# A change to a kernel

A Trainium2 kernel in Tile. Each change is traced through the code before it is run; then its result is given, and at the end why.

## The inputs

From the reference program:

~~~python
kernel_name = 'mk_conv_preact_d4_conv_nchw192_7a8d68'
~~~

The reference program's inputs, by name, type and shape:

~~~text
x: float32 [16, 192, 32, 32]
L0_conv_ln_w: float32 [192]
L0_conv_ln_b: float32 [192]
L0_conv_w_up: float32 [192, 768]
L0_conv_b_up: float32 [768]
L0_conv_conv_k: float32 [384, 4]
L0_conv_conv_b: float32 [384]
L0_conv_w_q: float32 [384, 384]
L0_conv_w_k: float32 [384, 384]
L0_conv_w_i: float32 [1152, 12]
L0_conv_b_i: float32 [12]
L0_conv_w_f: float32 [1152, 12]
L0_conv_b_f: float32 [12]
L0_conv_skip: float32 [384]
L0_conv_mh_w: float32 [384]
L0_conv_mh_b: float32 [384]
L0_conv_w_down: float32 [384, 192]
L0_conv_b_down: float32 [192]
L0_conv_w_lin: float32 [192, 192]
L0_conv_b_lin: float32 [192]
L0_conv_conv2_w: float32 [192, 192, 3, 3]
L0_conv_conv2_b: float32 [192]
L0_conv_bn_g: float32 [192]
L0_conv_bn_b: float32 [192]
L1_conv_preproj_w: float32 [6, 32]
L1_conv_preproj_b: float32 [6]
L1_conv_enc_w: float32 [2, 6, 3]
L1_conv_q_w: float32 [2, 6, 3]
L1_conv_k_w: float32 [2, 6, 3]
L1_conv_q_proj_w: float32 [4, 6]
L1_conv_q_proj_b: float32 [4]
L1_conv_k_proj_w: float32 [4, 6]
L1_conv_k_proj_b: float32 [4]
L1_conv_ln_gamma: float32 [4]
L1_conv_ln_beta: float32 [4]
L1_conv_raw_tau: float32 []
L1_conv_attn_gate: float32 []
L2_conv_w_off: float32 [18, 192, 3, 3]
L2_conv_b_off: float32 [18]
L2_conv_w_def: float32 [192, 1, 3, 3]
L3_conv_w_in: float32 [510, 192, 1, 1]
L3_conv_w_dw: float32 [1020, 1, 3, 3]
L3_conv_fft_w: float32 [510, 1, 1, 2, 2]
L3_conv_w_out: float32 [192, 510, 1, 1]
~~~

## The kernel

This version passes the check below. Parts that the changes do not touch are left out, as marked.

~~~python
import math
from contextlib import ExitStack
from types import SimpleNamespace
import numpy as np
import concourse.bass as bass
import concourse.tile as tile
from concourse import mybir
F32 = mybir.dt.float32
I32 = mybir.dt.int32
AF = mybir.ActivationFunctionType
ALU = mybir.AluOpType
AX = mybir.AxisListType
PSUM = bass.MemoryType.PSUM
ACT = {mybir.EngineType.Activation}
DRAM = bass.MemoryType.DRAM
HW = 1024
HS = 512
def groupstats(nc, pool, mm, cn, x):
    st = pool.tile([96, 2, 2, 6], F32, tag="gnst", name="gnst")
    mv = pool.tile([96, 2, 2], F32, tag="gnmv", name="gnmv")
    for k in range(2):
# ... lines 22 to 27 stand in the diff
    nc.vector.tensor_copy(gm, pg[:96, 0:2])
    dd = pool.tile([96, 2], F32, tag="gndd", name="gndd")
# ... lines 30 to 45 stand in the diff
V96 = {"bn_g": 0, "bn_b": 1}
V192 = {"ln_w": 0, "ln_b": 1, "b_lin": 2, "b_down": 3, "conv2_b": 4}
V128 = {"b_up": 0, "conv_k": 6, "conv_b": 18, "skip": 21, "mh_w": 24, "mh_b": 27}
def const_cols(nc, pool, cn, vals):
    t = pool.tile([128, len(vals)], F32, name="constcols")
    for j, (name, v) in enumerate(vals):
        nc.vector.memset(t[:, j:j + 1], v)
        setattr(cn, name, t[:, j:j + 1])
def load(nc, pool, ap, name, eng=None):
    t = pool.tile(list(ap.shape), F32, name=name)
    (eng or nc.sync).dma_start(t, ap)
    return t
def weave(streams):
    streams = [[s[2] if len(s) > 2 else 0.0, s[1], s[0]] for s in streams]
    while streams:
        s = min(streams, key=lambda s: s[0])
        try:
            s[0] += next(s[2]) / s[1]
        except StopIteration:
            streams.remove(s)
def phase_a(tc, d, ydram, stats, cn, nb):
    nc = tc.nc
    with ExitStack() as ctx:
        wp = ctx.enter_context(tc.tile_pool(name="a_w", bufs=1))
        pp = ctx.enter_context(tc.tile_pool(name="a_ps", bufs=3, space=PSUM))
        def mm(name="mm"):
            return pp.tile([128, 512], F32, tag="mm", name=name, bufs=3)
        se = pp.tile([128, 2, 2, 256], F32, tag="se", name="se", bufs=1)
        def ch(name="ch"):
            return pp.tile([128, 512], F32, tag="ch", name=name, bufs=3)
        dp = ctx.enter_context(tc.tile_pool(name="a_d", bufs=1, space=DRAM))
        gd = dp.tile([2 * nb, 4, 12, 128], F32, name="gd")
        sctx = ctx.enter_context(ExitStack())
        sp = sctx.enter_context(tc.tile_pool(name="a_s", bufs=1))
# ... lines 80 to 140 left out
        p1 = ctx.enter_context(tc.tile_pool(name="a_1", bufs=1))
        p2 = ctx.enter_context(tc.tile_pool(name="a_2", bufs=2))
# ... lines 143 to 172 left out
        def norm192(x):
# ... lines 174 to 186 left out
            gm = p2.tile([128, 2], F32, tag="gngm", name="gngm")
# ... lines 188 to 192 left out
            rs = p2.tile([128, 2], F32, tag="gnrs", name="gnrs")
# ... lines 194 to 211 left out
        def front(n, o):
# ... lines 213 to 221 left out
            xn = xs[b]
            sl = slice(hf * HS, (hf + 1) * HS)
            pm = mm("pmean")
# ... lines 225 to 227 left out
            pv = mm("pvar")
# ... lines 229 to 233 left out
            rs = t512("lnrs")
# ... lines 235 to 245 left out
            for ct in range(3):
# ... lines 247 to 251 left out
                nc.scalar.activation(cv, xin[:, ct, 0:HS], AF.Identity, bias=c128("conv_b", ct),
                                     scale=c128("conv_k", ct * 4))
# ... lines 254 to 267 left out
            gt = p1.tile([44, HS], F32, tag="gt", name="gt")
# ... lines 269 to 310 left out
            qT = p2.tile([128, 3, HS], F32, tag="qT", name="qT")
            kT = p2.tile([128, 3, HS], F32, tag="kT", name="kT")
# ... lines 313 to 337 left out
            for ct in range(3):
                nc.scalar.activation(xa[:, ct, :], xa[:, ct, :], AF.Identity, bias=c128("mh_b", ct),
                                     scale=c128("skip", ct))
            o.lin = lin
            o.hn, o.xin, o.ho, o.wtm, o.fcb, o.qT, o.kT = hn, xin, xa, wtm, fcb, qT, kT
        def quotients(c, num, ho):
            cs = slice(c * 128, (c + 1) * 128)
            den = p2.tile([128, 12], F32, tag="den", name="den")
# ... lines 346 to 362 left out
            ph = ch("ph")
# ... lines 364 to 396 left out
        def chunks(n, o):
            b, hf = n // 2, n % 2
            xin, ho, wtm, fcb, qT, kT = o.xin, o.ho, o.wtm, o.fcb, o.qT, o.kT
            if hf == 0:
                nc.vector.memset(cst, 0.0)
            for c in range(4):
# ... lines 403 to 426 left out
                num = p2.tile([128, 12, 33], F32, tag="num", name="num")
# ... lines 428 to 446 left out
                for ct in range(3):
# ... lines 448 to 454 left out
                    pt = p2.tile([128, 512], F32, tag="pt", name="pt")
# ... lines 456 to 458 left out
                    for h in range(4):
                        hh = ct * 4 + h
# ... lines 461 to 466 left out
                last = num
# ... lines 468 to 477 left out
        def conv(b):
            taps = [(0, 0), (0, 1), (0, 2), (1, 0), (1, 2)]
            assert late.made == b + 1
            for m in range(2):
# ... lines 482 to 488 left out
                for j in (1, 2, 0, 3):
                    pc = mm("pconv")[:, 0:n]
# ... lines 491 to 520 left out
        late = SimpleNamespace(todo=[7.2], made=0, convolved=0)
# ... lines 522 to 535 left out
        for hf in range(2):
# ... lines 537 to 552 left out
def circuits(tc, d, cn):
    nc = tc.nc
    with tc.tile_pool(name="q_1", bufs=1) as p1, tc.tile_pool(name="q_2", bufs=4) as p2:
# ... lines 556 to 596 left out
        def gate(st, i, g):
# ... lines 598 to 617 left out
        def cnot(st, i, j):
            new = fresh()
            if j == i + 1:
                def part(x, c_, t_):
# ... lines 622 to 624 left out
            else:
                def part(x, c_, t_):
# ... lines 627 to 642 left out
        nc.vector.tensor_copy(st[:, 1, :], cn.ident[0:64, 0:64])
# ... lines 644 to 650 left out
def phase_b(tc, d, out, ydram, stats, cn, nb):
    nc = tc.nc
    with ExitStack() as ctx:
        wp = ctx.enter_context(tc.tile_pool(name="b_w", bufs=1))
        p1 = ctx.enter_context(tc.tile_pool(name="b_1", bufs=1))
        p2 = ctx.enter_context(tc.tile_pool(name="b_2", bufs=2))
        dp = ctx.enter_context(tc.tile_pool(name="b_d", bufs=1, space=DRAM))
        pp = ctx.enter_context(tc.tile_pool(name="b_ps", bufs=2, space=PSUM))
        def big(name):
            return pp.tile([128, 1024], F32, tag="big", name=name, bufs=2)
        def mm(name):
            return pp.tile([128, 512], F32, tag="mm", name=name, bufs=2)
        def ps(tag):
            return pp.tile([128, 512], F32, tag=tag, name=tag, bufs=1)
        def sb(tag, bufs, n=HW):
            return lambda name: p2.tile([128, n], F32, tag=tag, name=name, bufs=bufs)
        v4, e4, u4 = sb("v4", 5), sb("e4", 3), sb("u4", 3)
# ... lines 668 to 674 stand in the diff
        preproj = load(nc, wp, d["preproj"], "preproj")
        rv = wp.tile([128, 16], F32, name="rv")
        nc.sync.dma_start(rv, d["rowvec"][0:1, 0:16].partition_broadcast(128).rearrange("q o n -> q (o n)"))
        def row(n):
            o, m = RV[n]
            return rv[:, o:o + m]
# ... lines 681 to 684 left out
        wdef = wp.tile([128, 9, 192], F32, name="wdef")
        nc.sync.dma_start(wdef.rearrange("p t c -> p (t c)"),
# ... lines 687 to 691 left out
        nc.vector.tensor_tensor(gridb, gridb, boff.unsqueeze(1).to_broadcast([128, 8, 18]), ALU.add)
# ... lines 693 to 698 left out
        nc.vector.scalar_tensor_tensor(wc, wc, -2.0, wb, ALU.mult, ALU.add)
        wout = wp.tile([128, 2, 2, 192], F32, name="wout")
        nc.sync.dma_start(wout, d["w_out"])
        win = wp.tile([96, 2, 512], F32, name="win")
        nc.sync.dma_start(win, d["w_in"].rearrange("(k p) a n -> p k (a n)", p=96))
        fft = wp.tile([128, 4, 2, 2], F32, name="fft")
# ... lines 705 to 709 left out
        amat = wp.tile([128, 2, 52], F32, name="amat")
# ... lines 711 to 718 left out
        nc.scalar.activation(tw[:, 3:4], tw[:, 2:3], AF.Ln)
        nc.vector.tensor_scalar(tw[:, 4:5], tw[:, 2:3], -1.0, 1e-30, ALU.add, ALU.max)
# ... lines 721 to 731 left out
        bnst = v4("bnst")[:96, 0:2 * nb * 12].rearrange("p (k b h s) -> p k b h s", k=2, b=nb, h=2)
        nc.sync.dma_start(bnst, stats.rearrange("(k p) b h s -> p k b h s", p=96))
# ... lines 734 to 738 left out
        nc.scalar.activation(bsc, bn[:, :, 1], AF.Ln, bias=cn.eps5[:96])
        nc.scalar.activation(bsc, bsc, AF.Exp, scale=-0.5)
        nc.vector.tensor_mul(bsc, bsc, v96[:, :, V96["bn_g"]])
        nc.vector.tensor_mul(bsh, bn[:, :, 0], bsc)
        nc.vector.tensor_sub(bsh, v96[:, :, V96["bn_b"]], bsh)
        xpad = p1.tile([96, 2, 34, 34], F32, name="xpad")
# ... lines 745 to 760 stand in the diff
        for i in range(2):
            t = dp.tile([1156, 768], F32, name=f"xg{i}")
            nc.sync.dma_start(t[0:4, :], zero[:4, 0:768])
# ... lines 764 to 769 stand in the diff
        left = [SimpleNamespace() for _ in range(nb)]
        done = [nb] + [0] * 4
        g = SimpleNamespace(**locals())
        def stream(i, work):
            for b in range(nb):
                assert done[i] > b
# ... lines 776 to 783 stand in the diff
    x = [v4("xb")[:96] for _ in range(2)]
    xn = [v4("y")[:96] for _ in range(2)]
    for k in range(2):
        nc.sync.dma_start(x[k], d["x"][b][k * 96:k * 96 + 96])
        nc.sync.dma_start(xn[k].rearrange("p (c n) -> p c n", c=2), g.ydram[b][k * 96:k * 96 + 96])
    yield 6.0
    for k in range(2):
        nc.scalar.activation(xn[k], xn[k], AF.Identity, bias=g.bsh[:, k:k + 1], scale=g.bsc[:, k:k + 1])
        nc.vector.scalar_tensor_tensor(xn[k], xn[k], 0.01, xn[k], ALU.mult, ALU.max)
# ... lines 793 to 800 stand in the diff
    for tt in range(8):
        for k in range(2):
            nc.tensor.matmul(pq[:, (tt * 2 + k) * 18:(tt * 2 + k) * 18 + 18],
                             xn[k][:, tt * 128:(tt + 1) * 128], g.preproj, start=True, stop=True)
    yield 10.0
    t1, t2 = v4("vec1"), v4("vec2")
    xq = t1[:, 0:288].rearrange("p (n q) -> p n q", q=6)
    nc.vector.tensor_tensor(xq, pq[:, 0:288].rearrange("p (n q) -> p n q", q=6),
                            row("preproj_b").unsqueeze(1).to_broadcast([128, 48, 6]), ALU.add)
    mu = p1.tile([128, 48], F32, tag="xqm", name="xqm")
    nc.vector.tensor_reduce(mu, xq, AX.X, ALU.add)
    nc.vector.tensor_scalar_mul(mu, mu, 1.0 / 6.0)
    nc.vector.tensor_tensor(xq, xq, mu.unsqueeze(2).to_broadcast([128, 48, 6]), ALU.subtract)
    sq = t2[:, 0:288].rearrange("p (n q) -> p n q", q=6)
    nc.vector.tensor_mul(sq, xq, xq)
    sd = p1.tile([128, 48], F32, tag="xqd", name="xqd")
    nc.vector.tensor_reduce(sd, sq, AX.X, ALU.add)
    nc.vector.tensor_scalar(sd, sd, 1.0 / 5.0, 1e-30, ALU.mult, ALU.max)
    nc.scalar.activation(sd, sd, AF.Ln)
    nc.scalar.activation(sd, sd, AF.Exp, scale=0.5)
    nc.vector.tensor_scalar_add(sd, sd, 1e-6)
    nc.vector.reciprocal(sd, sd)
    nc.vector.tensor_tensor(xq, xq, sd.unsqueeze(2).to_broadcast([128, 48, 6]), ALU.mult)
    cs = t1[:, 384:960].rearrange("p (g q c) -> p g q c", q=3, c=2)
    csv = cs.rearrange("p g q c -> p (g q) c")
    with g.tc.manual_schedule(engines=ACT):
        nc.scalar.preload_act_table_set("silu_and_others")
        nc.scalar.activation(xq, xq, AF.Tanh)
        nc.vector.scalar_tensor_tensor(sq, xq, -1.0, xq, ALU.mult, ALU.max)
        nc.scalar.activation(csv[:, :, 1], xq.rearrange("p n q -> p (n q)"), AF.Sin, scale=math.pi / 2)
        nc.scalar.activation(csv[:, :, 0], sq.rearrange("p n q -> p (n q)"), AF.Sin, scale=-math.pi / 2,
# ... lines 832 to 835 left out
    nc.vector.tensor_tensor(k4.rearrange("p g (a b) -> p g a b", a=2),
                            cs[:, :, 0, :].unsqueeze(3).to_broadcast([128, 96, 2, 2]),
                            cs[:, :, 1, :].unsqueeze(2).to_broadcast([128, 96, 2, 2]), ALU.mult)
    k8 = t2[:, 0:768].rearrange("p (n g a) -> p n g a", g=2, a=8)
    nc.vector.tensor_tensor(k8.rearrange("p n g (a b) -> p (n g) a b", b=2),
                            k4.unsqueeze(3).to_broadcast([128, 96, 4, 2]),
# ... lines 842 to 854 stand in the diff
            for j in range(4):
# ... lines 856 to 885 stand in the diff
    qk = p2.tile([128, 8, 2, 6, 4], F32, tag="qk", name="qk")
    for w in range(2):
        nc.scalar.activation(qk.rearrange("p (f j) w h d -> p f j w (h d)", f=2)[:, :, :, w, :],
                             pzt.rearrange("p (j w f c) -> p w f j c", j=4, w=2, f=2)[:, w, :, :, 0:24], AF.Identity)
    qf = qk.rearrange("p t w h d -> p (t w h) d")
    m4 = p1.tile([128, 96], F32, tag="m4", name="m4")
    nc.vector.tensor_reduce(m4, qf, AX.X, ALU.add)
    nc.vector.tensor_scalar_mul(m4, m4, 0.25)
    nc.vector.tensor_tensor(qf, qf, m4.unsqueeze(2).to_broadcast([128, 96, 4]), ALU.subtract)
    s4 = t2[:, 0:384].rearrange("p (n d) -> p n d", d=4)
    nc.vector.tensor_mul(s4, qf, qf)
    nc.vector.tensor_reduce(m4, s4, AX.X, ALU.add)
    nc.scalar.activation(m4, m4, AF.Ln, scale=0.25, bias=cn.eps5)
    nc.scalar.activation(m4, m4, AF.Exp, scale=-0.5)
    nc.vector.tensor_tensor(qf, qf, m4.unsqueeze(2).to_broadcast([128, 96, 4]), ALU.mult)
    nc.vector.tensor_tensor(qf, qf, row("gamma").unsqueeze(1).to_broadcast([128, 96, 4]), ALU.mult)
    nc.vector.tensor_tensor(qf, qf, row("beta").unsqueeze(1).to_broadcast([128, 96, 4]), ALU.add)
    kn = t2[:, 0:192].rearrange("p (t h d) -> p t h d", t=8, h=6)
    nc.vector.tensor_mul(kn, qk[:, :, 1], qk[:, :, 1])
    kr = p2.tile([128, 8, 6], F32, tag="kr", name="kr")
    nc.vector.tensor_reduce(kr, kn, AX.X, ALU.add)
# ... lines 907 to 949 stand in the diff
                pm = big("pmax").rearrange("p (h s) -> p h s", h=2)
                for hh in range(2):
                    r = slice(hh * 64, hh * 64 + 64)
                    nc.tensor.matmul(pm[:, hh, :], qT[r, tt * 128:(tt + 1) * 128], kT[r, hf * HS:(hf + 1) * HS],
# ... lines 954 to 1021 stand in the diff
        nc.sync.dma_start(dst, xt[q:])
    flat = xpad.rearrange("p k r w -> p k (r w)")
    for t2 in range(5):
        n = min(2, 9 - t2 * 2)
        pv = mm("pxt")
        for j in range(n):
            o = 4 + (t2 * 2 + j) * 128
            for k in range(2):
                nc.tensor.transpose(pv[:, (j * 2 + k) * 96:(j * 2 + k) * 96 + 96], flat[:, k, o:o + 128],
                                    cn.ident[:96, :96])
        xt = g.pairs("xt")
        nc.scalar.activation(xt[:, 0:n, :], pv[:, 0:n * 192].rearrange("p (t c) -> p t c", t=n), AF.Identity)
        for cr, sh in enumerate((0, 1, 34, 35)):
            if sh > 4 and t2 == 0:
                table(xt[:, 0:1, :], cr, 4 - sh, 0, 1, sh - 4)
                table(xt[:, 1:2, :], cr, 4 - sh, 1, 1, 0)
            else:
                table(xt[:, 0:n, :], cr, 4 - sh, t2 * 2, n, 0)
        yield 1.5
    po = mm("poffc")
    for t in range(9):
        dy, dx = t // 3, t % 3
        for k in range(2):
            for hf in range(2):
                q = (k * 2 + hf) * 32
                nc.tensor.matmul(po[q:q + 32, :], g.woff[:, k, t, :],
# ... lines 1048 to 1052 left out
    for j in range(4):
        nc.tensor.transpose(pf[:, j * 128:(j + 1) * 128], ot[:, j * 128:(j + 1) * 128], cn.ident)
# ... lines 1055 to 1058 left out
    nc.vector.tensor_tensor(posv, pfv[:, 0, :, :, 0:18], g.gridb.rearrange("p (f j) c -> p f j c", f=2), ALU.add)
    nc.vector.tensor_tensor(posv, pfv[:, 1, :, :, 0:18], posv, ALU.add)
# ... lines 1061 to 1069 left out
    nc.vector.tensor_scalar(t1, pos, -1.0, 1.0, ALU.mult, ALU.add)
    flv = fl.rearrange("p (n c) -> p n c", c=2)
    iv = p1.tile([128, n // 2], F32, tag="iv", name="iv")
    nc.vector.scalar_tensor_tensor(iv, flv[:, :, 0], 34.0, flv[:, :, 1], ALU.mult, ALU.add)
    ix = p2.tile([128, n // 2], I32, tag="ix", name="ix")
    nc.vector.tensor_scalar_add(ix, iv, 35.0)
    w4 = p2.tile([128, 4, n // 2], F32, tag="w4", name="w4")
    pv_ = pos.rearrange("p (n c) -> p n c", c=2)
    qv_ = t1.rearrange("p (n c) -> p n c", c=2)
    for cr in range(4):
# ... lines 1080 to 1132 stand in the diff
    nc.vector.tensor_sub(sv[1], xv[:, :, 0], xv[:, :, 1])
    hdt = u8("had2")[:96]
    hd = hdt.rearrange("p (i j k n) -> p i j k n", i=2, j=2, k=2)
    for j in range(2):
        rv_ = sv[j].rearrange("p (k y r w) -> p (k y) r w", k=2, r=2, w=16)
# ... lines 1138 to 1150 stand in the diff
            ph = g.big("phad").rearrange("p (i j n) -> p i j n", i=2, j=2)
            for f in range(4):
# ... lines 1153 to 1166 stand in the diff
        for o, op in enumerate((ALU.subtract, ALU.add)):
            for ab in range(2):
                nc.vector.tensor_tensor(oe[ab][:, o * HS:(o + 1) * HS], g.pad[:, ab, 0, 16:528], g.pad[:, ab, 1, 16:528], op)
        for o in range(2):
            for ab in range(2):
                v = col(oe[ab][:, o * HS:(o + 1) * HS])
                dst = col(g.pad[:, ab, 2 + o, 16:528])
                if o == 0:
                    nc.vector.tensor_sub(dst[:, :, 1:16], v[:, :, 0:15], v[:, :, 1:16])
                    nc.scalar.activation(dst[:, :, 0:1], v[:, :, 0:1], AF.Copy, scale=-1.0)
                else:
                    nc.vector.tensor_sub(dst[:, :, 0:15], v[:, :, 1:16], v[:, :, 0:15])
# ... lines 1179 to 1186 stand in the diff
            dv = [u4("dc") for ab in range(2)]
            def step(ab, v, dy, out, add, act=False):
                o = ((ab * 2 + gt) * 2 + eo) * 3 + dy
                src, w = g.pad[:, ab, v, dy * 16:dy * 16 + HS], g.wdw[:, o, (1, 2, 0, 3)[v]:(1, 2, 0, 3)[v] + 1]
                if act:
                    nc.scalar.activation(out, src, AF.Copy, scale=w)
                else:
                    nc.vector.scalar_tensor_tensor(out, src, w, add, ALU.mult, ALU.add)
            half = [[dv[ab][:, c * HS:(c + 1) * HS] for c in range(2)] for ab in range(2)]
            for dy in range(3):
                for v in range(2):
                    for ab in range(2):
                        step(ab, v, dy, half[ab][v], half[ab][v], act=(dy == 0))
                if dy:
                    yield 3.6
            for dy in range(3):
                if dy == 0:
                    tot = [g.xp("tot") for ab in range(2)]
                    for ab in range(2):
                        nc.vector.tensor_add(tot[ab], half[ab][0], half[ab][1])
                    for ab in range(2):
                        nc.vector.tensor_sub(half[ab][1], half[ab][0], half[ab][1])
                for c in range(2):
                    for ab in range(2):
                        step(ab, 2 + c, dy, half[ab][c], tot[ab] if dy + c == 0 else half[ab][c])
                yield 3.6 if dy else 7.2
            with g.tc.manual_schedule(engines=ACT):
# ... lines 1214 to 1232 stand in the diff
        cp = ctx.enter_context(tc.tile_pool(name="c_1", bufs=1))
        dp = ctx.enter_context(tc.tile_pool(name="c_d", bufs=1, space=DRAM))
        cn = SimpleNamespace()
        cn.ident = load(nc, cp, d["ident"], "ident")
        cn.g6 = load(nc, cp, d["g6"], "g6")
        const_cols(nc, cp, cn, [("eps5", 1e-5), ("one", 1.0), ("lnsc", -0.5 * math.log(32.0)), ("hpi", math.pi / 2)])
        cn.lqk = cp.tile([128, 2, 128], F32, name="lqk")
        ydram = dp.tile([nb, 192, 2, HS], F32, name="ydram")
        stats = dp.tile([192, nb, 2, 6], F32, name="stats")
        circuits(tc, d, cn)
        phase_a(tc, d, ydram, stats, cn, nb)
        phase_b(tc, d, out, ydram, stats, cn, nb)
def pack(inp):
# ... lines 1246 to 1250 left out
    nb = f["x"].shape[0]
    a = {"x": f["x"].reshape(nb, 192, 1024)}
    last = np.r_[0:192, 128:192]
    def parts(v):
        v = v[last]
        return v.reshape(2, 128, *v.shape[1:]).swapaxes(0, 1)
    a["w_up"] = parts(L0["w_up"])
    a["v192"] = parts(np.stack([L0[n] for n in ("ln_w", "ln_b", "b_lin", "b_down", "conv2_b")], 1))
# ... lines 1259 to 1317 left out
    c = {"ident": np.eye(128)}
    r = np.arange(96)
    c["g6"] = (r[:, None] // 6 == r[None] // 6) / 6.0
    g = parts(parts((np.arange(192)[:, None] // 6 == np.arange(192)[None] // 6) / 6.0).transpose(2, 0, 1))
# ... lines 1322 to 1335 left out
def kernel(**inputs):
    import concourse.bacc as bacc
    from concourse.bass_utils import run_bass_kernel_spmd
    arrays = pack(inputs)
    nb = arrays["x"].shape[0]
    nc = bacc.Bacc("TRN2", target_bir_lowering=False, num_devices=1)
    d = {k: nc.dram_tensor(k + "_in", v.shape, F32, kind="ExternalInput").ap() for k, v in arrays.items()}
    out = nc.dram_tensor("out", [nb, 192, HW], F32, kind="ExternalOutput").ap()
    with tile.TileContext(nc) as tc:
        network(tc, d, out, nb)
    r = run_bass_kernel_spmd(nc, [{k + "_in": v for k, v in arrays.items()}], core_ids=[0])
    return r.results[0]["out"].reshape(nb, 192, 32, 32)
~~~

## The check

Each version is built for the chip and then run in the instruction-level simulator with its race detector on. The run must end, and the outputs must be finite and agree with the reference within bounds. A version can fail by a data race, a semaphore race, a deadlock, NaN or inf, wrong values, a read of memory that it has not written, or a refusal by the build. The simulator fills memory that was never written with NaN and refuses most reads of bytes that still belong to an earlier tile. Tile gives a tile its slot at its first write; tiles of one tag take their slots in the order in which the code first writes them, while other ready work may be reordered; a deadlock over slots is found when the kernel is built. The race detector takes semaphore waits and drains, with what follows from them, as order. Queue order serves between TensorE's matmuls and transposes, except in the row-tile case below; on another engine it does not order a compute instruction's write after an earlier compute instruction's read, whatever the distance. It also counts as data races, when nothing orders them, two engines on one PSUM bank and 32-partition quadrant, reads included; two matmuls from different row tiles of one tiling mode into one bank and quadrant; and two Pool instructions in which different Q7 cores both read or both write the same 16 partitions, the cores being counted from each operand's start partition. A wait on an engine's compute instruction covers its earlier compute instructions. Most reads of SBUF or PSUM bytes last written under another tensor's name are refused, padding included.

## Change 1, to the kernel above

~~~diff
--- before.py
+++ after.py
@@ -22,6 +22,7 @@
         for h in range(2):
             nc.vector.bn_stats(st[:, k, h, :], x[k][:, h * HS:(h + 1) * HS])
         nc.vector.bn_aggr(mv[:, k, :], st[:, k, :, :].rearrange("p a b -> p (a b)"))
+    yield 1.5
     pg = mm("pgn")
     nc.tensor.matmul(pg[:96, 0:2], cn.g6, mv[:, :, 0], start=True, stop=True)
     gm = pool.tile([96, 2], F32, tag="gngm", name="gngm")
@@ -30,16 +31,19 @@
     nc.vector.tensor_sub(dd, mv[:, :, 0], gm)
     nc.vector.tensor_mul(dd, dd, dd)
     nc.vector.tensor_add(dd, dd, mv[:, :, 1])
+    yield 1.5
     pv = mm("pgv")
     nc.tensor.matmul(pv[:96, 0:2], cn.g6, dd, start=True, stop=True)
+    yield 1.5
     rs = pool.tile([96, 2], F32, tag="gnrs", name="gnrs")
     nc.scalar.activation(rs, pv[:96, 0:2], AF.Ln, bias=cn.eps5[:96])
     nc.scalar.activation(rs, rs, AF.Exp, scale=-0.5)
     return gm, rs
 def groupnorm(nc, pool, mm, cn, x, out):
-    gm, rs = groupstats(nc, pool, mm, cn, x)
+    gm, rs = yield from groupstats(nc, pool, mm, cn, x)
     nm = pool.tile([96, 2], F32, tag="gnnm", name="gnnm")
     nc.vector.scalar_tensor_tensor(nm, gm, -1.0, rs, ALU.mult, ALU.mult)
+    yield 1.5
     for k in range(2):
         xk = x[k] if len(out[k].shape) == 2 else x[k].rearrange("p (r w) -> p r w", w=32)
         nc.scalar.activation(out[k], xk, AF.Identity, bias=nm[:, k:k + 1], scale=rs[:, k:k + 1])
@@ -668,7 +672,7 @@
         u8 = sb("u8", 2, 2048)
         psit, xp, u384 = sb("psit", 2, HS), sb("xp", 3, HS), sb("u384", 2, 384)
         def pairs(name):
-            return p2.tile([128, 2, 192], F32, tag="acc", name=name, bufs=4)
+            return p2.tile([128, 2, 192], F32, tag="acc", name=name, bufs=5)
         def xtile(name):
             return p2.tile([96, 2, HW], F32, tag="x", name=name, bufs=2)
         v96 = load(nc, wp, d["v96"], "v96b")
@@ -745,16 +749,16 @@
         nc.gpsimd.memset(xpad, 0.0)
         pad = p1.tile([128, 2, 4, 34 * 16], F32, name="pad")
         nc.gpsimd.memset(pad, 0.0)
-        vo = p1.tile([128, 8, 3, 96], F32, name="vo")
-        nc.vector.memset(vo[:, :, :, 32:64], 1.0)
-        qp_, kp_, kt_, qt_ = [], [], [], []
-        for i in range(2):
-            for name, into, n in (("qp", qp_, 560), ("kp", kp_, 560), ("kt", kt_, HW), ("qt", qt_, HW)):
-                if name == "kp" and i:
-                    continue
-                t = p1.tile([128, n], F32, name=f"{name}{i}")
-                nc.gpsimd.memset(t, 0.0)
-                into.append(t.rearrange("p (t c) -> p t c", t=8) if n == 560 else t)
+        vo = [p1.tile([128, 8, 96], F32, name=f"vo{i}") for i in range(3)]
+        for t in vo:
+            nc.vector.memset(t[:, :, 32:64], 1.0)
+        qp, kp = (p1.tile([128, 8, 70], F32, name=name) for name in ("qp", "kp"))
+        kt_, qt_ = ([p1.tile([128, HW], F32, name=f"{name}{i}") for i in range(2)] for name in ("kt", "qt"))
+        for t in [qp, kp] + kt_ + qt_:
+            nc.gpsimd.memset(t, 0.0)
+        for o in (0, 64):
+            nc.vector.memset(qp[:, :, o + 4:o + 5], 1.0)
+            nc.vector.memset(kp[:, :, o + 5:o + 6], 1.0)
         zero = e4("zero")
         nc.vector.memset(zero[:35, 0:768], 0.0)
         xg = []
@@ -764,6 +768,7 @@
             nc.sync.dma_start(t[1121:1156, :], zero[:35, 0:768])
             xg.append(t)
         xnd = dp.tile([nb, 192, HW], F32, name="xnd")
+        mxd = dp.tile([nb * 3, 2, 8 * 128], F32, name="mxd")
         x1d, x2d, x3d = (dp.tile([nb, 192, HW], F32, name=f"x{i}d") for i in range(1, 4))
         def rows(ap):
             return ap.rearrange("p (r w) -> p r w", w=32)
@@ -776,8 +781,8 @@
                 yield from work(g, b, left[b])
                 done[i + 1] = b + 1
         nc.scalar.preload_act_table_set("natural_log_exp_and_others")
-        weave([(stream(0, vectors), 86.0), (stream(1, attention), 189.6, 1.1), (stream(2, layer2), 144.5, 2.2),
-               (stream(3, layer3), 121.4, 3.5)])
+        weave([(stream(0, vectors), 86.0), (attention(g), 205.8, 1.27), (layer2(g), 155.5, 2.49),
+               (stream(3, layer3), 131.9, 3.78)])
 def vectors(g, b, left):
     nc, cn, p1, p2, d = g.nc, g.cn, g.p1, g.p2, g.d
     big, mm, v4, row = g.big, g.mm, g.v4, g.row
@@ -793,8 +798,8 @@
         xc = x[k].rearrange("p (n c) -> p c n", c=2)
         nc.vector.tensor_add(xc, xc, xn[k].rearrange("p (c n) -> p c n", c=2))
         nc.sync.dma_start(g.x1d[b, k * 96:k * 96 + 96, :], x[k])
-    groupnorm(nc, p2, mm, cn, x, xn)
-    yield 8.0
+    yield from groupnorm(nc, p2, mm, cn, x, xn)
+    yield 2.0
     for k in range(2):
         nc.sync.dma_start(g.xnd[b, k * 96:k * 96 + 96, :], xn[k])
     pq = mm("pqub")
@@ -842,13 +847,15 @@
                             cs[:, :, 2, :].unsqueeze(2).to_broadcast([128, 96, 4, 2]), ALU.mult)
     zr = p1.tile([128, HS], F32, tag="zr", name="zr")
     k8v = k8.rearrange("p (t h) g a -> p t h g a", h=6)
-    for pr in range(3):
+    def products(pr):
         psi = v4("psi").rearrange("p (t h a b) -> p t h a b", t=8, h=2, a=8)
         for hh in range(2):
             nc.vector.tensor_tensor(psi[:, :, hh],
                                     k8v[:, :, pr * 2 + hh, 0, :].unsqueeze(3).to_broadcast([128, 8, 8, 8]),
                                     k8v[:, :, pr * 2 + hh, 1, :].unsqueeze(2).to_broadcast([128, 8, 8, 8]), ALU.mult)
-        psi = psi.rearrange("p t h a b -> p t (h a b)")
+        return psi.rearrange("p t h a b -> p t (h a b)")
+    psi = products(0)
+    for pr in range(3):
         ps = []
         for hf in range(2):
             pt = mm("ppsi")
@@ -856,30 +863,35 @@
                 nc.tensor.transpose(pt[:, j * 128:(j + 1) * 128], psi[:, hf * 4 + j, :], cn.ident)
             ps.append(g.psit("psiT"))
             nc.scalar.activation(ps[hf], pt, AF.Identity)
-        yield 4.0
-        prob = {}
+            yield 2.0
+        pz = mm("pz")
+        def expect(w, hf, prob):
+            q = (w * 2 + hf) * 32
+            for hh in range(2):
+                o = 20 - (pr * 2 + hh) * 4
+                nc.tensor.matmul(pz[q:q + 32, :], g.amat[:, w, o:o + 32], prob[:, hh * HS:(hh + 1) * HS],
+                                 start=(hh == 0), stop=(hh == 1))
+        ready = None
         for w in range(2):
             for hf in range(2):
                 pc = big("pcirc")
                 for hh in range(2):
                     r = slice(hh * 64, hh * 64 + 64)
                     nc.tensor.matmul(pc[:, hh * HS:(hh + 1) * HS], cn.lqk[r, w, :], ps[hf][r, :], start=True, stop=True)
-                prob[w, hf] = v4("prob")
-                nc.scalar.activation(prob[w, hf], pc, AF.Square)
-            yield 4.0
-        pz = mm("pz")
-        for hh in range(2):
-            o = 20 - (pr * 2 + hh) * 4
-            for w in range(2):
-                for hf in range(2):
-                    q = (w * 2 + hf) * 32
-                    nc.tensor.matmul(pz[q:q + 32, :], g.amat[:, w, o:o + 32], prob[w, hf][:, hh * HS:(hh + 1) * HS],
-                                     start=(hh == 0), stop=(hh == 1))
+                prob = v4("prob")
+                nc.scalar.activation(prob, pc, AF.Square)
+                yield 2.5
+                if ready:
+                    expect(*ready)
+                ready = w, hf, prob
+        if pr < 2:
+            psi = products(pr + 1)
+        yield 2.0
+        expect(*ready)
         if pr == 0:
             nc.scalar.activation(zr, pz, AF.Identity, bias=g.projb)
         else:
             nc.vector.tensor_tensor(zr, zr, pz, ALU.add)
-        yield 4.0
     pzt = mm("pzt")
     for j in range(4):
         nc.tensor.transpose(pzt[:, j * 128:(j + 1) * 128], zr[:, j * 128:(j + 1) * 128], cn.ident)
@@ -907,43 +919,38 @@
     nc.vector.tensor_scalar_mul(kr, kr, g.rtau[:, 1:2])
     left.qk, left.kr = qk, kr
     yield 4.0
-def attention(g, b, left):
+def attention(g):
     nc, cn, p2 = g.nc, g.cn, g.p2
-    big, e4, row = g.big, g.e4, g.row
-    qk, kr, vo = left.qk, left.kr, g.vo
-    xn = [g.v4("xn")[:96] for _ in range(2)]
-    for k in range(2):
-        nc.sync.dma_start(xn[k], g.xnd[b, k * 96:k * 96 + 96, :])
-    for t2 in range(4):
-        pv = g.mm("pv")
-        for j in range(2):
-            tt = t2 * 2 + j
-            for k in range(2):
-                nc.tensor.transpose(pv[:, (j * 2 + k) * 96:(j * 2 + k) * 96 + 96],
-                                    xn[k][:, tt * 128:(tt + 1) * 128], cn.ident[:96, :96])
-        for o in range(2):
-            nc.scalar.activation(vo[:, t2 * 2:t2 * 2 + 2, :, o * 64:o * 64 + 32].rearrange("p a h e -> p (a h) e"),
-                                 pv[:, 0:384].rearrange("p (a o e) -> p a o e", o=2, e=32)[:, :, o, :], AF.Copy,
-                                 scale=row("gate"))
-    yield 3.0
+    big, e4, row, left = g.big, g.e4, g.row, g.left
+    pairs = [(b, pr) for b in range(g.nb) for pr in range(3)]
     def rows_of(src, dst):
         pt = big("paug")
         for j in range(8):
             nc.tensor.transpose(pt[:70, j * 128:(j + 1) * 128], src[:, j, :], cn.ident)
         nc.scalar.activation(dst[:70], pt[:70], AF.Identity)
-    def largest(pr):
-        qp, kp, kT, qT = g.qp_[pr % 2], g.kp_[0], g.kt_[pr % 2], g.qt_[0]
+    def largest(i):
+        b, pr = pairs[i]
+        assert g.done[1] > b
+        qk, kr, vo = left[b].qk, left[b].kr, g.vo[pr]
+        qp, kp, kT, qT = g.qp, g.kp, g.kt_[i % 2], g.qt_[i % 2]
+        xn = g.v4("xn")[:64]
+        nc.sync.dma_start(xn, g.xnd[b, pr * 64:pr * 64 + 64, :])
         for hh in range(2):
             h, o = pr * 2 + hh, hh * 64
             nc.vector.tensor_copy(qp[:, :, o:o + 4], qk[:, :, 0, h, :])
-            nc.vector.memset(qp[:, :, o + 4:o + 5], 1.0)
-            nc.vector.memset(qp[:, :, o + 5:o + 6], 0.0)
             nc.vector.tensor_scalar_mul(kp[:, :, o:o + 4], qk[:, :, 1, h, :], g.rtau[:, 0:1])
             nc.vector.tensor_copy(kp[:, :, o + 4], kr[:, :, h])
-            nc.vector.memset(kp[:, :, o + 5:o + 6], 1.0)
+        yield 2.0
         rows_of(kp, kT)
         rows_of(qp, qT)
-        yield 5.0
+        yield 3.0
+        pv = g.mm("pv").rearrange("p (t h e) -> p t h e", t=8, h=2)
+        for tt in range(8):
+            nc.tensor.transpose(pv[:, tt].rearrange("p h e -> p (h e)"), xn[:, tt * 128:(tt + 1) * 128],
+                                cn.ident[:64, :64])
+        for hh in range(2):
+            nc.scalar.activation(vo[:, :, hh * 64:hh * 64 + 32], pv[:, :, hh, :], AF.Copy, scale=row("gate"))
+        yield 2.0
         mx = p2.tile([128, 8, 2, 2], F32, tag="mx", name="mx")
         for tt in range(8):
             for hf in range(2):
@@ -954,68 +961,102 @@
                                      start=True, stop=True)
                 nc.vector.tensor_reduce(mx[:, tt, hf, :], pm, AX.X, ALU.max, negate=True)
                 yield 1.2
-        nc.vector.tensor_tensor(qp.rearrange("p t c -> p c t")[:, 5::64, :].rearrange("p h t -> p t h"),
-                                mx[:, :, 0, :], mx[:, :, 1, :], ALU.min)
-    att = g.xtile("att")
-    def values(pr):
-        kT, qT = g.kt_[pr % 2], g.qt_[1]
-        rows_of(g.qp_[pr % 2], qT)
+        mq = p2.tile([128, 16], F32, tag="mq", name="mq")
+        nc.vector.tensor_tensor(mq.rearrange("p (h t) -> p t h", h=2), mx[:, :, 0, :], mx[:, :, 1, :], ALU.min)
+        pm = g.mm("pmq")
+        nc.tensor.transpose(pm[:16, 0:128], mq, cn.ident)
+        mr = p2.tile([16, 128], F32, tag="mr", name="mr")
+        nc.scalar.activation(mr, pm[:16, 0:128], AF.Identity)
+        nc.sync.dma_start(g.mxd[i].rearrange("h (t n) -> (h t) n", t=8), mr)
+        for hh in range(2):
+            nc.sync.dma_start(qT[hh * 64 + 5:hh * 64 + 6, :], g.mxd[i, hh:hh + 1, :])
+        yield 1.0
+    todo = SimpleNamespace(sums=lambda: None, ends=iter(()))
+    def values(i):
+        b, pr = pairs[i]
+        kT, qT, vo = g.kt_[i % 2], g.qt_[i % 2], g.vo[pr]
         for hf in range(2):
             s = slice(hf * HS, (hf + 1) * HS)
-            po = g.ps("pav")
-            for t2 in range(4):
-                pe = []
-                for j in range(2):
-                    tt = t2 * 2 + j
-                    ps = big("pscore")
-                    for hh in range(2):
-                        r = slice(hh * 64, hh * 64 + 64)
-                        nc.tensor.matmul(ps[:, hh * HS:(hh + 1) * HS], kT[r, tt * 128:(tt + 1) * 128], qT[r, s],
-                                         start=True, stop=True)
-                    pe.append(e4("pexp"))
-                    nc.scalar.activation(pe[j], ps, AF.Exp)
-                    if j == 0:
-                        yield 1.2
-                for j in range(2):
-                    tt = t2 * 2 + j
-                    for hh in range(2):
-                        nc.tensor.matmul(po[hh * 64:hh * 64 + 64], vo[:, tt, pr, hh * 32:hh * 32 + 64],
-                                         pe[j][:, hh * HS:(hh + 1) * HS], start=(tt == 0), stop=(tt == 7))
-                yield 3.3
+            po = []
+            def weigh(tt, pe, po=po):
+                if tt == 0:
+                    po.append(g.ps("pav"))
+                for hh in range(2):
+                    nc.tensor.matmul(po[0][hh * 64:hh * 64 + 64], vo[:, tt, hh * 32:hh * 32 + 64],
+                                     pe[:, hh * HS:(hh + 1) * HS], start=(tt == 0), stop=(tt == 7))
+            last = None
+            for tt in range(8):
+                ps = big("pscore")
+                for hh in range(2):
+                    r = slice(hh * 64, hh * 64 + 64)
+                    nc.tensor.matmul(ps[:, hh * HS:(hh + 1) * HS], kT[r, tt * 128:(tt + 1) * 128], qT[r, s],
+                                     start=True, stop=True)
+                pe = e4("pexp")
+                nc.scalar.activation(pe, ps, AF.Exp)
+                yield 1.2
+                if tt == 0:
+                    todo.sums()
+                else:
+                    weigh(*last)
+                    if tt == 1:
+                        yield from todo.ends
+                last = tt, pe
+                yield 1.2
             pc = p2.tile([128, HS], F32, tag="pavc", name="pavc", bufs=1)
-            nc.scalar.activation(pc, po, AF.Identity)
             rd = p2.tile([128, HS], F32, tag="rd", name="rd", bufs=1)
-            for hh in range(2):
-                h = pr * 2 + hh
-                num, den = (slice(0, 32), slice(32, 64)) if hh == 0 else (slice(96, 128), slice(64, 96))
-                nc.scalar.activation(rd[num, :], pc[den], AF.Ln)
-                nc.scalar.activation(rd[num, :], rd[num, :], AF.Exp, scale=-1.0)
-                nc.vector.tensor_tensor(att[(h % 3) * 32:(h % 3) * 32 + 32, h // 3, s], pc[num], rd[num, :], ALU.mult)
+            parts = [(slice(0, 32), slice(32, 64)), (slice(96, 128), slice(64, 96))]
+            def sums(last=last, weigh=weigh, po=po, pc=pc, rd=rd):
+                weigh(*last)
+                nc.scalar.activation(pc, po[0], AF.Identity)
+                for num, den in parts:
+                    nc.scalar.activation(rd[num, :], pc[den], AF.Ln)
+                    nc.scalar.activation(rd[num, :], rd[num, :], AF.Exp, scale=-1.0)
+            def ends(hf=hf, s=s, pc=pc, rd=rd):
+                if pr + hf == 0:
+                    left[b].x = g.xtile("att")
+                att = left[b].x
+                for hh, (num, den) in enumerate(parts):
+                    h = pr * 2 + hh
+                    nc.vector.tensor_tensor(att[(h % 3) * 32:(h % 3) * 32 + 32, h // 3, s], pc[num], rd[num, :],
+                                            ALU.mult)
+                yield 1.0
+                if pr + hf == 3:
+                    for k in range(2):
+                        x1 = g.v4("x1")[:96]
+                        nc.sync.dma_start(x1, g.x1d[b, k * 96:k * 96 + 96, :])
+                        nc.vector.tensor_add(att[:, k, :], att[:, k, :], x1)
+                        nc.sync.dma_start(g.x2d[b, k * 96:k * 96 + 96, :], att[:, k, :])
+                        yield 1.5
+                    g.done[2] = b + 1
+            todo.sums, todo.ends = sums, ends()
     yield from largest(0)
-    for pr in range(3):
-        ahead = largest(pr + 1) if pr < 2 else iter(())
-        for cost in values(pr):
+    for i in range(len(pairs)):
+        ahead = largest(i + 1) if i + 1 < len(pairs) else iter(())
+        for n, cost in enumerate(values(i)):
             yield cost
-            yield next(ahead, 0.0)
+            if n % 4 < 3:
+                yield next(ahead, 0.0)
         for cost in ahead:
             yield cost
-    for k in range(2):
-        x1 = g.v4("x1")[:96]
-        nc.sync.dma_start(x1, g.x1d[b, k * 96:k * 96 + 96, :])
-        nc.vector.tensor_add(att[:, k, :], att[:, k, :], x1)
-        nc.sync.dma_start(g.x2d[b, k * 96:k * 96 + 96, :], att[:, k, :])
-        yield 3.0
-    left.x = att
-def layer2(g, b, left):
-    yield from layer2_offsets(g, b, left)
-    yield from layer2_gathers(g, b, left)
-def layer2_offsets(g, b, left):
+    todo.sums()
+    yield from todo.ends
+def layer2(g):
+    late = SimpleNamespace(tail=iter(()))
+    for b in range(g.nb):
+        assert g.done[2] > b
+        yield from layer2_offsets(g, b, g.left[b], late)
+        yield from layer2_gathers(g, b, g.left[b], late)
+    yield from late.tail
+def layer2_offsets(g, b, left, late):
     nc, cn, p1, p2, mm = g.nc, g.cn, g.p1, g.p2, g.mm
     xpad, x = g.xpad, left.x
     xg = g.xg[b % 2]
-    groupnorm(nc, p2, mm, cn, [x[:, k, :] for k in range(2)],
-              [xpad[:, k, 1:33, 1:33] for k in range(2)])
-    yield 5.0
+    norm = groupnorm(nc, p2, mm, cn, [x[:, k, :] for k in range(2)],
+                     [xpad[:, k, 1:33, 1:33] for k in range(2)])
+    yield next(norm)
+    yield from late.tail
+    yield from norm
+    yield 2.0
     def table(xt, cr, u, t0, n, q):
         dst = bass.AP(tensor=xg.tensor, offset=xg.offset + (u + 128 * t0 + q) * 768 + cr * 192,
                       ap=[[768, 128 - q], [128 * 768, n], [1, 192]])
@@ -1080,53 +1121,63 @@
         nc.vector.tensor_mul(w4[:, cr, :], (pv_ if cr // 2 else qv_)[:, :, 0], (pv_ if cr % 2 else qv_)[:, :, 1])
     left.ix, left.w4 = ix, w4
     yield 6.0
-def layer2_gathers(g, b, left):
+def layer2_gathers(g, b, left, late):
     nc, cn, p2, mm = g.nc, g.cn, g.p2, g.mm
     xg, ix, w4 = g.xg[b % 2], left.ix, left.w4
-    def corner(cr, part):
-        for acc, j, gt, c in part:
-            a, v, w = acc[:, j, :], gt[:, cr * 192:(cr + 1) * 192], w4[:, cr, c:c + 1]
-            if cr == 0:
-                nc.scalar.activation(a, v, AF.Copy, scale=w)
-            else:
-                nc.vector.scalar_tensor_tensor(a, v, w, a, ALU.mult, ALU.add)
-    for hf in range(2):
-        for j2 in range(2):
+    taps = [(block, t) for block in range(4) for t in range(9)]
+    def first(n):
+        block, t = taps[n]
+        part = []
+        acc = g.pairs("acc")
+        for j in range(2):
+            c = (block * 2 + j) * 9 + t
+            gt = p2.tile([128, 768], F32, tag="gt", name="gt", bufs=6)
+            nc.gpsimd.indirect_dma_start(out=gt, out_offset=None, in_=xg,
+                                         in_offset=bass.IndirectOffsetOnAxis(ap=ix[:, c:c + 1], axis=0))
+            part.append((j, gt, c))
+        for j, gt, c in part:
+            nc.scalar.activation(acc[:, j, :], gt[:, 0:192], AF.Copy, scale=w4[:, 0, c:c + 1])
+        return acc, part
+    def tail(block, po):
+        df = g.u384("df")
+        nc.scalar.activation(df, po[:, 0:384], AF.Identity)
+        s = slice(block * 256, block * 256 + 256)
+        x = g.xp("x2")[:96].rearrange("p (k s) -> p k s", k=2)
+        nc.sync.dma_start(x, g.x2d[b, :, s].rearrange("(k p) s -> p k s", p=96))
+        yield 1.0
+        pt = mm("pdt")[:96].rearrange("p (k s) -> p k s", k=2)
+        for k in range(2):
+            for j in range(2):
+                nc.tensor.transpose(pt[:, k, j * 128:(j + 1) * 128],
+                                    df[:, j * 192 + k * 96:j * 192 + k * 96 + 96], cn.ident)
+        yield 1.0
+        nc.vector.tensor_add(x, x, pt)
+        nc.sync.dma_start(g.x3d[b, :, s].rearrange("(k p) s -> p k s", p=96), x)
+        if block == 3:
+            g.done[3] = b + 1
+    coming = first(0)
+    for n, (block, t) in enumerate(taps):
+        (acc, part), coming = coming, first(n + 1) if n + 1 < len(taps) else None
+        for cr in range(1, 4):
+            for j, gt, c in part:
+                nc.vector.scalar_tensor_tensor(acc[:, j, :], gt[:, cr * 192:(cr + 1) * 192], w4[:, cr, c:c + 1],
+                                               acc[:, j, :], ALU.mult, ALU.add)
+        nc.vector.tensor_mul(acc, acc, g.wdef[:, t, :].unsqueeze(1).to_broadcast([128, 2, 192]))
+        if t == 0:
+            yield from late.tail
             po = g.ps("pdef")
-            for t in range(9):
-                part = []
-                acc = g.pairs("acc")
-                for j in range(2):
-                    c = (hf * 4 + j2 * 2 + j) * 9 + t
-                    gt = p2.tile([128, 768], F32, tag="gt", name="gt", bufs=6)
-                    nc.gpsimd.indirect_dma_start(out=gt, out_offset=None, in_=xg,
-                                                 in_offset=bass.IndirectOffsetOnAxis(ap=ix[:, c:c + 1], axis=0))
-                    part.append((acc, j, gt, c))
-                for cr in range(4):
-                    corner(cr, part)
-                nc.vector.tensor_mul(acc, acc, g.wdef[:, t, :].unsqueeze(1).to_broadcast([128, 2, 192]))
-                nc.tensor.matmul(po[:, 0:384], cn.ident, acc.rearrange("p j c -> p (j c)"),
-                                 start=(t == 0), stop=(t == 8))
-                yield 3.0
-            df = g.u384("df")
-            nc.scalar.activation(df, po[:, 0:384], AF.Identity)
-            pt = mm("pdt")[:96].rearrange("p (k s) -> p k s", k=2)
-            for k in range(2):
-                for j in range(2):
-                    nc.tensor.transpose(pt[:, k, j * 128:(j + 1) * 128],
-                                        df[:, j * 192 + k * 96:j * 192 + k * 96 + 96], cn.ident)
-            s = slice(hf * HS + j2 * 256, hf * HS + j2 * 256 + 256)
-            x = g.xp("x2")[:96].rearrange("p (k s) -> p k s", k=2)
-            nc.sync.dma_start(x, g.x2d[b, :, s].rearrange("(k p) s -> p k s", p=96))
-            nc.vector.tensor_add(x, x, pt)
-            nc.sync.dma_start(g.x3d[b, :, s].rearrange("(k p) s -> p k s", p=96), x)
+        nc.tensor.matmul(po[:, 0:384], cn.ident, acc.rearrange("p j c -> p (j c)"), start=(t == 0), stop=(t == 8))
+        yield 3.0
+        if t == 8:
+            late.tail = tail(block, po)
 def layer3(g, b, left):
     nc, cn, p2 = g.nc, g.cn, g.p2
     mm, u8, u4 = g.mm, g.u8, g.u4
     x = g.xtile("x3")
     nc.sync.dma_start(x, g.x3d[b].rearrange("(k p) s -> p k s", p=96))
     yield 2.0
-    gm, rs = groupstats(nc, p2, mm, cn, [x[:, k, :] for k in range(2)])
+    stats = groupstats(nc, p2, mm, cn, [x[:, k, :] for k in range(2)])
+    yield next(stats)
     xv = x.rearrange("p k s -> p (k s)").rearrange("p (n c) -> p n c", c=2)
     sv = [u4("had1")[:96] for j in range(2)]
     nc.vector.tensor_add(sv[0], xv[:, :, 0], xv[:, :, 1])
@@ -1138,13 +1189,15 @@
         for i, op in enumerate((ALU.add, ALU.subtract)):
             nc.vector.tensor_tensor(hd[:, i, j, :, :].rearrange("p k (y w) -> p (k y) w", w=16),
                                     rv_[:, :, 0, :], rv_[:, :, 1, :], op)
+    yield 7.0
+    gm, rs = yield from stats
     nm = p2.tile([96, 2], F32, tag="gnnm", name="gnnm")
     nc.vector.scalar_tensor_tensor(nm, gm, -4.0, rs, ALU.mult, ALU.mult)
     hf_ = hdt.rearrange("p (f k n) -> p f k n", f=4, k=2)
     for k in range(2):
         nc.scalar.activation(hf_[:, 0, k, :], hf_[:, 0, k, :], AF.Identity, bias=nm[:, k:k + 1], scale=rs[:, k:k + 1])
         nc.scalar.activation(hf_[:, 1:4, k, :], hf_[:, 1:4, k, :], AF.Copy, scale=rs[:, k:k + 1])
-    yield 9.0
+    yield 2.0
     ge, hev = [], [None, None]
     def rows_in(gt):
         for ab in range(2):
@@ -1153,14 +1206,19 @@
                 for k in range(2):
                     nc.tensor.matmul(ph[:, f // 2, f % 2, :], g.win[:, k, ab * 256 + gt * 128:ab * 256 + gt * 128 + 128],
                                      hd[:, f // 2, f % 2, k, :], start=(k == 0), stop=(k == 1))
+                if f % 2:
+                    yield 1.0
+            low = [g.u384("low")[:, 0:256] for j in range(2)]
             for j in range(2):
-                low = g.u384("low")[:, 0:256]
-                nc.scalar.activation(low, ph[:, 1, j, :], AF.Copy, scale=g.fft[:, 2 + j, ab, gt:gt + 1])
+                nc.scalar.activation(low[j], ph[:, 1, j, :], AF.Copy, scale=g.fft[:, 2 + j, ab, gt:gt + 1])
+            yield 1.0
+            for j in range(2):
                 dst = g.pad[:, ab, j, 16:528].rearrange("p (y r w) -> p r y w", r=2, w=16)
                 for r, op in enumerate((ALU.add, ALU.subtract)):
                     nc.vector.scalar_tensor_tensor(dst[:, r], ph[:, 0, j, :].rearrange("p (y w) -> p y w", w=16),
-                                                   g.fft[:, j, ab, gt:gt + 1], low.rearrange("p (y w) -> p y w", w=16),
+                                                   g.fft[:, j, ab, gt:gt + 1], low[j].rearrange("p (y w) -> p y w", w=16),
                                                    ALU.mult, op)
+            yield 0.5
     def planes():
         oe = [u4("oe") for ab in range(2)]
         col = lambda ap: ap.rearrange("p (y w) -> p y w", w=16)
@@ -1179,8 +1237,7 @@
                     nc.scalar.activation(dst[:, :, 15:16], v[:, :, 15:16], AF.Copy, scale=-1.0)
     for gt in range(2):
         ge.append(u8("gelu").rearrange("p (e s) -> p e s", e=2))
-        rows_in(gt)
-        yield 6.0
+        yield from rows_in(gt)
         planes()
         yield 4.0
         for eo in range(2):
@@ -1214,19 +1271,22 @@
                 nc.scalar.activation(ge[gt][:, eo, :], dv[0], AF.Gelu)
                 nc.scalar.preload_act_table_set("natural_log_exp_and_others")
             nc.vector.tensor_mul(ge[gt][:, eo, :], ge[gt][:, eo, :], dv[1])
+    def total(m, s, po):
+        xo = g.xp("xo")[:96]
+        nc.sync.dma_start(xo, g.x3d[b, m * 96:m * 96 + 96, s])
+        xc = xo.rearrange("p (n c) -> p c n", c=2)
+        nc.vector.tensor_add(xc, xc, po[:96].rearrange("p (c n) -> p c n", c=2))
+        nc.sync.dma_start(g.out[b, m * 96:m * 96 + 96, s], xo)
     for m in range(2):
         for hf in range(2):
-            s = slice(hf * HS, (hf + 1) * HS)
             po = mm("pout")
             for i in range(4):
-                nc.tensor.matmul(po[:96], g.wout[:, i // 2, i % 2, m * 96:(m + 1) * 96], ge[i // 2][:, i % 2, :].rearrange("p (c n) -> p c n", c=2)[:, :, hf * 256:hf * 256 + 256],
+                nc.tensor.matmul(po[:96], g.wout[:, i // 2, i % 2, m * 96:(m + 1) * 96],
+                                 ge[i // 2][:, i % 2, :].rearrange("p (c n) -> p c n", c=2)[:, :, hf * 256:hf * 256 + 256],
                                  start=(i == 0), stop=(i == 3))
-            xo = g.xp("xo")[:96]
-            nc.sync.dma_start(xo, g.x3d[b, m * 96:m * 96 + 96, s])
-            xc = xo.rearrange("p (n c) -> p c n", c=2)
-            nc.vector.tensor_add(xc, xc, po[:96].rearrange("p (c n) -> p c n", c=2))
-            nc.sync.dma_start(g.out[b, m * 96:m * 96 + 96, s], xo)
-            yield 1.0
+            yield 1.5
+            total(m, slice(hf * HS, (hf + 1) * HS), po)
+            yield 0.5
 def network(tc, d, out, nb):
     nc = tc.nc
     with ExitStack() as ctx:
~~~

### Trace

1. The hunks, in order.
- groupstats/groupnorm become generators; yields now sit between "pgn", "pgv" (tag "mm", 2 PSUM slots) and their readers.
- Tag "acc" goes from 4 to 5 bufs.
- vo splits into three [128,8,96] tiles; qp, kp single; constant columns set once.
- New DRAM tile mxd [nb*3,2,1024].
- weave: attention(g) and layer2(g) leave stream(); new weights and offsets; done[2], done[3] set by hand.
- vectors: products(), pz created earlier, expect() deferred by one prob.
- attention: pairs (b, pr), the maximum goes through mq, pmq, mr, mxd into qT rows 5 and 69; sums and ends deferred.
- layer2: late.tail, first() one tap ahead.
- layer3: stats split, low list, total().

2. SBUF growth per partition. "acc": +1536 B. qp1 is removed: 560*4 = -2240 B. vo: 3*8*96*4 = 9216 B before and after. mq: 64 B * 2 = 128 B. mr: 512 B * 2 = 1024 B. Net +448 B. PSUM tags are unchanged: 4+2+1+1 = 8 banks.

3. When is the residual added in attention? ends() has `if pr + hf == 3:`. pr runs 0..2, hf 0..1; the sum 3 occurs only at pr=2, hf=1, the last half. `pr + hf == 0` only at the first. ends closes over pr and b of its own values(i) frame, so the values are right. The final `todo.sums()` and `yield from todo.ends` flush the last half.

4. pc and rd have bufs=1. For half A, pc is created at the end of A's loop, first written in sums at tt==0 of the next half, read in ends at tt==1. The next pc is first written one half later, after those reads are traced. "pav": po A gets its last weigh in sums at tt==0; po B is created in weigh(0), called at tt==1, after `activation(pc, po[0])`. One slot suffices. The initial todo.ends is an empty iterator.

5. Is vo[pr] overwritten too early? values(i) reads vo[pr] up to the deferred weigh(7) inside values(i+1), tt==0. largest(i+1) writes vo[(pr+1)%3], largest(i+2) vo[(pr+2)%3], largest(i+3) runs during values(i+2). Three tiles cover it. kT, qT of parity i: the score matmuls of values(i) are not deferred, and largest(i+2) starts in values(i+1). Traced after the reads.

6. qT contents. qp column 5 stays 0 from the gpsimd memset, column 4 is 1. rows_of writes qT[:70]; the mxd DMA overwrites rows 5 and 69 with the negated max. On reuse rows_of resets row 5 to 0 before the pmax matmuls. mq columns are (h t); the transpose gives mr rows h*8+t, 128 tokens each; mxd[i] "(h t) n" matches, and mxd[i,hh] is 1024 tokens in order t*128+n. All of largest(i+1) is drained by `for cost in ahead` before values(i+1). The memsets of 1.0 follow the zeroing in trace order on the same tiles.

7. pv in largest: xn [64,128] transposed to [128,64], 8 times 64 = 512 columns, one bank. Channels pr*64+hh*32 go to vo columns hh*64..+32, as the old "(a o e)" split did. xn is loaded, then held over two yields in tag "v4".

8. vectors. pz is first written at expect(0,0), after the second prob, and read after the last expect, several yields later: one of two "mm" slots is held by this stream over about 9.5 cost units. Quadrant q gets start at hh=0 and stop at hh=1, each group in its own quadrant; the Trainium skill, "PSUM — Partial Sum Buffer", states groups in different quadrants of a bank are independent. Other streams rotate through the second slot. products(pr+1) writes psi before expect(*ready); psi of pr is already consumed by the transposes.

9. Can "mm" deadlock? Tiles held across yields: pqub, poffc, pz, pgv (yield before its Ln), pdt (yield before add), pout (yield before total). With two held by two streams, a third stream writes a new mm tile by a matmul whose slot needs a reader traced later. Tiles of a tag are first written in code order, but other work may be reordered, so the reader on ScalarE or VectorE can go ahead. pgv's Ln, pdt's add and pout's add need no further mm tile. pz's release needs remaining expects, which need "big" and "v4" slots. Those "big" tiles are ordered behind other streams' big tiles: pscore, pmax, paug are consumed without mm. phad needs u384 low, ordered behind df, which needs pdef and is last read by the transposes into pdt, an mm tile. Likely no cycle arises through these.

10. "v4", 5 slots. vectors holds t1, t2 over the pr loop (k8 in t2; t2 again later; t1 until k8 is formed), plus prob, next prob, psi. attention's xn waits on `pv = g.mm("pv")`. Case: pz holds one mm slot, pv needs the other, which frees by step 9. Live at worst in the trace: in the pr loop t2, two probs or prob and psi, and xn or x1: 4; at batch start two xb, two y, and xn or x1: 5. prob frees by expect into pz; pz's first write is ordered behind earlier mm tiles only. x frees after groupnorm, xn after pqub. This is tight, yet each holder has a path to release.

11. layer3: `yield next(stats)` runs through bn_aggr; mv (p2, 2 bufs) is held for 7 units. gnmv and gngm are shared by three streams; a third writer waits for pgn and dd of the first, whose pgn is traced later than the third's own pgn? If layer3 holds mv A, stream X writes B and finishes, stream Y writes C needing A's slot or B's. Slots come from a free pool, so B's serves. Three concurrent norms are needed for trouble.

12. Build-time asserts depend on the weave. `assert g.done[1] > b` in largest(3) now fires at the start of values(2), about two thirds through batch 0 of attention. Offset 1.27 + about 0.67 = 1.94 by a rough count: prologue largest(0) costs 7+19.2+1 = 27.2, each pair 38.4+27.2+2 = 67.6; largest(3) starts at 27.2+135.2 = 162.4, /205.8 = 0.79, time 2.06. vectors costs: new pr loop 3*(4+10+2) = 48, against old 3*16 = 48; norm 6+2 = 8. So 86 holds and batch 1 ends at 2.0 < 2.06. Per batch attention is 3*67.6+3 = 205.8, matching. done[2]=1 at about 27.2+202.8+3.6+4 = 237.6 less, 1.27+1.16 = 2.43 < 2.49. done[3] comes in the next batch's tail: 2.49+1+3.5/155.5, about 3.51 < 3.78. For the last batch the tail is flushed directly.

13. layer2 tail. late.tail is set at t==8 and run at t==0 of the next block before `po = g.ps("pdef")`; an exhausted generator yields nothing. "gt": first(n+1) adds 2 to 2 live, 4 of 6. xg parity and ix, w4 (2 bufs) are unaffected. c = (block*2+j)*9+t equals the old index. tail of block 3 reads x2d[b] through its closure. xtile "x" (2 slots): att(b+1) is created near time 2.7, att(b) released at about 2.55, x3 is short-lived until the Hadamard and stats.

14. low holds both u384 slots for one yield; its readers need only ph and pad.

15. No certain fault appears. Possible ones: a slot deadlock over "mm"/"v4", then space. The riskiest new access is the DMA into qT rows 5 and 69, closed by `for cost in ahead` before values(i+1) and Tile's dependency on that tile. The costs match the weights, so a pass is expected.

Verdict before the run: it passes the check (chance of passing: 77 in 100).

### Result

The version passed the check. It also gave the right result on a Trainium2 chip.

## Why change 1 passed

A near version deadlocked:

~~~text
DeadlockException: Deadlock detected!
Tile qk_21429 (needed by I-21430, InstActivation from kernel.py::902) is waiting for a slot of tag 'qk' (without tag= or offset=, a tile's tag is its name) of pool 'b_2' (bufs=2); all of that tag's slots are held by qk_20925, qk_21177.
Tile y_21702 (needed by I-21706, InstDMACopy from kernel.py::795) is waiting for a slot of tag 'v4' of pool 'b_2' (bufs=5); all of that tag's slots are held by vec2_21256, vec2_21508, xb_21699, xb_21700, y_21701.
If the tiles on a line above must be live at the same time, raise bufs= for their tag or give some of them another tag.
  line 1406, in kernel: with tile.TileContext(nc) as tc:
~~~

From that version to this one:

~~~diff
--- before.py
+++ after.py
@@ -60,5 +60,4 @@
     (eng or nc.sync).dma_start(t, ap)
     return t
-TOT = {}
 def weave(streams):
     streams = [[s[2] if len(s) > 2 else 0.0, s[1], s[0]] for s in streams]
@@ -66,6 +65,5 @@
         s = min(streams, key=lambda s: s[0])
         try:
-            c = next(s[2]); s[0] += c / s[1]
-            TOT[s[2].__qualname__ if 0 else id(s[2])] = TOT.get(id(s[2]), [s[1], 0.0]); TOT[id(s[2])][1] += c
+            s[0] += next(s[2]) / s[1]
         except StopIteration:
             streams.remove(s)
@@ -784,6 +782,6 @@
                 done[i + 1] = b + 1
         nc.scalar.preload_act_table_set("natural_log_exp_and_others")
-        weave([(stream(0, vectors), 86.0), (attention(g), 190.0, 40), (layer2(g), 144.5, 80),
-               (stream(3, layer3), 121.4, 120)])
+        weave([(stream(0, vectors), 86.0), (attention(g), 205.8, 1.27), (layer2(g), 155.5, 2.49),
+               (stream(3, layer3), 131.9, 3.78)])
 def vectors(g, b, left):
     nc, cn, p1, p2, d = g.nc, g.cn, g.p1, g.p2, g.d
@@ -1406,5 +1404,4 @@
     with tile.TileContext(nc) as tc:
         network(tc, d, out, nb)
-    print("TOT", [(w, t, t/nb, t/nb/2) for w, t in TOT.values()]); raise SystemExit
     r = run_bass_kernel_spmd(nc, [{k + "_in": v for k, v in arrays.items()}], core_ids=[0])
     return r.results[0]["out"].reshape(nb, 192, 32, 32)
~~~

The weak place is the hand-over of `qk` from vectors to attention. Tag "qk" has two slots (`bufs=2` in pool `b_2`), so batch b's tile must be released before batch b+2's is written.

The offsets in `weave([...])` keep this right. `weave` always advances the stream with the lowest clock. With `(attention(g), 205.8, 1.27)`, the last reader of batch 0's `qk`, `largest(2)`, is traced near 1.27 + 95/205.8 = 1.73. The third `qk` comes near 2.95.

The near version had `(attention(g), 190.0, 40)`, so vectors, about 1.0 per batch, ran ahead with no attention work traced. The message shows the result. qk_21429 waits on qk_20925 and qk_21177. Two `vec2` tiles stay live, because `t2` is written again after `qk` (`s4`, `kn`). With two `xb` and one `y`, they fill all five "v4" slots, and y_21702 stalls.

The deciding rule is Tile's, as the check states it: tiles of one tag are first written in code order. The message does not name attention's side. The code and that rule supply it: `largest(1)` reads `qk` into `qp` only after `rows_of` has read `qp`, and the "paug" tile of `rows_of` queues in tag "big" behind the `pcirc` tiles of the batch whose `y` stalls. The deadlock was found while building, so no program existed to reach a chip.

The trace in hindsight. The forecast was right. Step 12 decided it by checking the weave offsets, but only against the asserts. No step counted the two slots of "qk", where the near version deadlocked.

Step 8, "about 9.5 cost units", is false: pz is held over 2.5 + 2.5 + 2.0 = 7.0.

Step 1 is false for "pgn": `nc.vector.tensor_copy(gm, pg[:96, 0:2])` follows its matmul with no yield between; only "pgv" has a yield before its reader. Step 11, "held for 7 units", is false: mv is held over `yield next(stats)` and `yield 7.0`, 1.5 + 7.0 = 8.5.

Step 12, "237.6 less ... 2.43", is false. It omits the interleaved `largest(4)` costs and counts one `ends` yield too many. The true count is 229 + 17 = 246, time about 2.47, still under 2.49.

"86 holds" and the 155.5 behind 3.51 rested on left-out lines. The pass settles the slot doubts of steps 9 to 11 and the space doubt.

To carry over. When a change moves the start offsets or weights of interleaved streams, list each tile handed from one stream to another. Check that its last reader is traced before the producer needs more than `bufs` tiles of that tag.
